# A change to a kernel

A Trainium2 kernel in raw Bass. Each change is traced through the code before it is run; then its result is given, and at the end why.

## The inputs

From the reference program:

~~~python
kernel_name = 'mk_perceiver_d2_seqx_r8_5d47d2'
~~~

The reference program's inputs, by name, type and shape:

~~~text
x: float32 [2, 128, 256]
ctx_2048: float32 [2, 2048, 256]
itok_BxS_0_1023: int32 [2, 128]
L0_xattn_W_kvc: float32 [256, 64]
L0_xattn_W_dq: float32 [256, 96]
L0_xattn_W_uq: float32 [96, 2048]
L0_xattn_W_qr: float32 [96, 1024]
L0_xattn_W_uk: float32 [64, 2048]
L0_xattn_W_kr: float32 [64, 64]
L0_xattn_W_uv: float32 [64, 2048]
L0_xattn_W_o: float32 [2048, 256]
L0_attn_W_in: float32 [1024, 256]
L0_attn_conv_w: float32 [512, 4]
L0_attn_conv_b: float32 [512]
L0_attn_W_x: float32 [160, 512]
L0_attn_W_dt: float32 [512, 128]
L0_attn_b_dt: float32 [512]
L0_attn_A_log: float32 [512, 16]
L0_attn_Dp: float32 [512]
L0_attn_W_out: float32 [256, 512]
L0_ffn_W1: float32 [1024, 256]
L0_ffn_W2: float32 [256, 1024]
L1_xattn_Wq: float32 [256, 256]
L1_xattn_bq: float32 [256]
L1_xattn_Wkv: float32 [256, 512]
L1_xattn_bkv: float32 [512]
L1_xattn_Wp: float32 [256, 256]
L1_xattn_bp: float32 [256]
L1_attn_weight_qkv: float32 [768, 256]
L1_attn_weight_out: float32 [256, 256]
L1_ffn_router_weight: float32 [8, 256]
L1_ffn_sh_gate: float32 [1024, 256]
L1_ffn_sh_up: float32 [1024, 256]
L1_ffn_sh_down: float32 [256, 1024]
L1_ffn_r_gate: float32 [128, 256]
L1_ffn_r_up: float32 [128, 256]
L1_ffn_r_down: float32 [256, 128]
~~~

## The kernel

This version passes the check below. Parts that the changes do not touch are left out, as marked.

~~~python
from contextlib import ExitStack
import concourse.bass as bass
from concourse import mybir
ALU = mybir.AluOpType
ACT = mybir.ActivationFunctionType
AX = mybir.AxisListType
F32 = mybir.dt.float32
BF16 = mybir.dt.bfloat16
F16 = mybir.dt.float16
U8 = mybir.dt.uint8
I32 = mybir.dt.int32
P = 128
B, L, D = 2, 128, 256
T = B * L
CH = D // P
NKEY = 2048
KEYS = B * NKEY
# ... lines 18 to 20 left out
H = 16
HD, KVC, QC, R = 128, 64, 96, 64
LOOKBACK = 8
WIN = LOOKBACK + 1
GQ = P // H
NG = T // GQ
GB = NG // B
GK = GQ * WIN
GK1 = GK + 1
# ... lines 30 to 35 stand in the diff
HW = D // H
PAIRS = H // 2
CK = 512
CT = CK // P
NC = KEYS // CK
KT = KEYS // P
# ... lines 42 to 52 stand in the diff
KT_AT = 25880
UNITS = B * H
def adds(c):
    per = NC // B
    return c // per * (per - 1) + max(c % per, 1)
class Chain:
    def __init__(self, engine, semaphore):
        self.engine, self.semaphore, self.n, self.off = engine, semaphore, 0, 0
    def __call__(self, ins):
# ... lines 62 to 68 stand in the diff
        def sem(name):
            return ctx.enter_context(nc.semaphore(name))
        def dram(name, shape, dt):
            return nc.dram_tensor(name, shape, dt).ap()
        ps = ctx.enter_context(nc.psum_tensor("ps", [P, 8, 512], F32))
        cst = sb("cst", [P, CST])
# ... lines 75 to 81 stand in the diff
        ln_st = sb("ln_st", [P, B, 6])
        ln_mv = sb("ln_mv", [P, B, 2])
        ln_ve = sb("ln_ve", [P, B])
        ln_rs = sb("ln_rs", [P, B])
        neghalf = sb("neghalf", [P, B])
        w1 = sb("w1", [P, W1])
        vrow = sb("vrow", [P, PAIRS, KT * 2 * HW], F16)
        arena = sb("arena", [P, ARENA])
        at = [0]
        def phase(start=0):
            at[0] = start
        def take(shape, dt=F32, rows=P):
            n = 1
            for s in shape:
                n *= s
            words = n if dt in (F32, I32) else (n + 1) // 2 if dt in (BF16, F16) else n // 4
            a = arena[0:rows, at[0]:at[0] + words]
            at[0] += words
            assert at[0] <= ARENA, (at[0], ARENA)
            if dt != F32:
                a = a.bitcast(dt)
            if len(shape) > 1:
                names = "abcd"[:len(shape)]
                a = a.rearrange(f"p ({' '.join(names)}) -> p {' '.join(names)}",
                                **{k: s for k, s in zip(names[1:], shape[1:])})
            return a
# ... lines 108 to 161 left out
        phase()
        kvm = take([NG, KVC], rows=1)
        taken = [0]
        def part(n):
# ... lines 166 to 172 stand in the diff
        conv_b, b_dt, dskip = part(ET), part(ET), part(ET)
        a_log = part(ET * DS).rearrange("p (t s) -> p t s", t=ET)
        w_kv = part(CH * 2 * D).rearrange("p (c n) -> p c n", c=CH)
        b_k, b_v = part(D), part(CH)
        assert taken[0] == W1
        phase()
        xpad = take([ET, B, LP])
        zT = take([ET * T])
        acc = take([ET, T])
# ... lines 182 to 188 stand in the diff
        dA = take([2, ET, T])
        dbx = take([2, ET, T])
        hst = take([2, ET * T])
        hc = take([2, ET, T])
        bcb = take([4, T])
        w2_at = at[0]
        w2 = take([W2])
        cx_at = at[0]
        cx = take([CT, D])
        cT = take([CH, CK])
        kmx = take([CT * H])
        krs = take([CT * H])
# ... lines 201 to 206 stand in the diff
        vT_at = at[0]
        vT = take([CH, KEYS])
        vmx = take([CH, NC + 1])
        vsc = sb("vsc", [P, CH])
# ... lines 211 to 213 left out
        vqb = take([CH, KEYS], BF16)
        w_f1 = w2[:, 0:CH * FF].rearrange("p (c n) -> p c n", c=CH)
        w_f2 = w2[:, CH * FF:CH * FF + FT * D].rearrange("p (c n) -> p c n", c=FT)
        phase()
        hq = take([FT, T])
# ... lines 219 to 235 stand in the diff
        b_q = take([D])
        w_p = take([CH, D])
        b_p = take([D])
        w3a = at[0] - w3_at
        ptr = take([4, 1024], F16)
# ... lines 241 to 279 left out
        pe_step = sem("pe_step")
# ... lines 281 to 295 left out
        ld_w1 = sem("ld_w1")
# ... lines 297 to 301 left out
        hc_made = sem("hc_made")
# ... lines 303 to 314 left out
        qT_sb = sem("qT_sb")
        qz_dve = sem("qz_dve")
        qz_pool = sem("qz_pool")
        s_read = sem("s_read")
        ld_w2 = sem("ld_w2")
        dt_sb = sem("dt_sb")
# ... lines 321 to 326 left out
        ptr_used = sem("ptr_used")
# ... lines 328 to 332 left out
        idx_ready = sem("idx_ready")
        got_rows = [sem(f"got_rows{k}") for k in range(2)]
# ... lines 335 to 345 stand in the diff
        identb_ready = sem("identb_ready")
        wq_made = sem("wq_made")
# ... lines 348 to 381 left out
        t_ps = sem("t_ps")
        ptr_sb = [sem(f"ptr_sb{k}") for k in range(2)]
# ... lines 384 to 420 left out
        def bank(k, at_, n, row=0, rows=P):
            return ps[row:row + rows, k, at_:at_ + n]
        block = ctx.enter_context(nc.Block())
        @block.sync
        def _(sp):
            sp.dma_start(seg_i[:, :], seg_d).then_inc(ld_seg, 16)
            sp.dma_start(xres[:, :, :], x_d).then_inc(ld_x, 16)
            sp.dma_start(cst[:, :], cst_d).then_inc(ld_cst, 16)
            sp.dma_start(segg_i[:, :], segrep_d).then_inc(ld_segg, 16)
            sp.dma_start(w0a[:, :], w0a_d).then_inc(ld_w0a, 16)
            sp.dma_start(w0q[:, :], w0q_d).then_inc(ld_w0q, 16)
            def chunk(c):
# ... lines 433 to 440 left out
            sp.dma_start(w0b[:, :], w0b_d).then_inc(ld_w0b, 16)
# ... lines 442 to 452 left out
            sp.dma_start(w1[:, :], w1_d).then_inc(ld_w1, 16)
# ... lines 454 to 456 left out
            def context(i):
                if i:
                    sp.wait_ge(cx_tr, i)
                sp.dma_start(cx[:, :, :], ctx_d[i * CK:(i + 1) * CK, :].rearrange("(p t) d -> p t d", t=CT)).then_inc(ld_cx, 16)
# ... lines 461 to 466 left out
            sp.dma_start(w2[:, :], w2_d).then_inc(ld_w2, 16)
            sp.wait_ge(dt_sb, 2)
            sp.dma_start(bc_scr.rearrange("s a t -> a s t"), bcT[0:2 * DS, :]).then_inc(st_bc, 16)
# ... lines 470 to 473 left out
            for i in range(1, NC):
                if i + 1 < NC:
                    context(i + 1)
# ... lines 477 to 482 stand in the diff
            for a in range(2 * CT):
                sp.dma_start(ks_scr.rearrange("h (j a p) -> a h j p", a=2 * CT, p=P)[a], ksT[a * H:(a + 1) * H, :, :])\
# ... lines 485 to 491 left out
            sp.dma_start(w3b, w3_d[:, w3a:W3]).then_inc(ld_w3b, 16)
            sp.wait_ge(vr_tr, 8)
            head_scales(1)
            for h in range(2, H):
                sp.wait_ge(s_read, 8 * (h - 2) + 8)
                head_scales(h)
            sp.wait_ge(y_ready, 2)
            sp.dma_start(out_d, xres[:, :, :]).then_inc(st_out, 16)
            sp.wait_ge(st_out, 16)
        @block.gpsimd
        def _(pool):
# ... lines 503 to 518 left out
            for p in range(PAIRS):
                pool.wait_ge(rq_ready, p + 1)
                r = rq[R:2 * R, p % 2]
                pool.tensor_tensor(qT[R:2 * R, :, 2 * p:2 * p + 2, :], r[:, 0].rearrange("p o (g i) -> p g o i", i=GQ),
                                   r[:, 1].rearrange("p o (g i) -> p g o i", i=GQ), ALU.add).then_inc(qr_sb, 1)
            pool.wait_ge(qr_sb, PAIRS)
            for c in range(NC):
                b, k = c * B // NC, c % (NC // B)
                pool.wait_ge(ld_cs[c % 2], 16 * (c // 2 + 1))
                if k == 0:
                    continue
                if k > 1:
# ... lines 531 to 536 stand in the diff
                if i:
# ... lines 538 to 561 stand in the diff
        def _(act):
            link = Chain(act, act_chain)
            def columns(k):
                act.wait_ge(ln_tr, k + 1)
# ... lines 566 to 571 stand in the diff
            for k in range(2):
                act.activation(w_qrs[0:QC, :, k * half:(k + 1) * half], w_qr[0:QC, :, (1 - k) * half:(2 - k) * half], ACT.Copy)\
                   .then_inc(wq_made, 1)
            act.wait_ge(pe_step, WABS)
            for n in range(2):
                act.activation(w_qall[0:QC, 8 * n:8 * n + 8, 0:KVC],
                               bank(n, 0, 512, 0, QC).rearrange("p (h k) -> p h k", h=8), ACT.Copy).then_inc(wabs_sb, 1)
# ... lines 579 to 582 left out
            act.activation(q_cT[0:QC, :], bank(7, 0, T, 0, QC), ACT.Copy).then_inc(qlat_sb, 1)
# ... lines 584 to 591 left out
            for p in range(PAIRS):
                act.wait_ge(qpair, p + 1)
                act.activation(qT[0:KVC, :, 2 * p:2 * p + 2, :],
                               bank(p % 2, 0, 512, 0, KVC).rearrange("p (o g i) -> p g o i", o=2, i=GQ),
                               ACT.Copy).then_inc(qa_sb, 1)
# ... lines 597 to 608 left out
            for n in range(6):
                act.wait_ge(kt_tr, n + 1)
                act.activation(kcat[:, n // 3, 3 * (n % 3):3 * (n % 3) + 3, :],
                               bank(4 + n % 2, 0, 3 * P).rearrange("p (j k) -> p j k", j=3), ACT.Copy).then_inc(kt_sb, 1)
# ... lines 613 to 622 left out
            for n in range(8):
                if n == 1:
                    act.wait_ge(pe_step, MTR)
                    act.activation(mT[:, :], bank(7, 8, B * CH), ACT.Copy, scale=1.0 / NKEY).then_inc(mtr_sb, 1)
# ... lines 627 to 631 left out
                act.activation(pT[0:GK1, 4 * n:4 * n + 4, :], bank(2 + n % 2, 0, 512, 0, GK1)
                               .rearrange("p (g r) -> p g r", g=4), ACT.Copy).then_inc(pt_sb, 1)
            columns(1)
            def context_columns(i):
# ... lines 636 to 638 left out
                for c in range(CH):
                    act.activation(cT[:, c, :], bank(c, 0, CK), ACT.Copy).then_inc(cT_sb, 1)
            act.wait_ge(ld_w1, 16)
            for m in range(4):
# ... lines 643 to 645 left out
                if m < 2:
                    act.activation(xpad[:, 2 * m:2 * m + 2, :, DC - 1:LP], bank(m, 0, 512)
                                   .rearrange("p (t b l) -> p t b l", t=2, b=B), ACT.Copy).then_inc(xz_sb, 1)
# ... lines 649 to 652 left out
                else:
                    act.activation(zT[:, (m - 2) * 512:(m - 1) * 512], bank(m, 0, 512), ACT.Copy).then_inc(xz_sb, 1)
            act.wait_ge(conv, 2)
            act.activation(th[:, :], acc.rearrange("p t n -> p (t n)"), ACT.Tanh, scale=0.5).then_inc(xc_tanh, 1)
            act.wait_ge(xz_sb, 6)
            act.activation(hst[:, 0, :], zT[:, :], ACT.Tanh, scale=0.5).then_inc(z_tanh, 1)
            link(act.activation(aneg[:, :, :], a_log, ACT.Exp))
            act.activation(aneg[:, :, :], aneg[:, :, :], ACT.Copy, scale=-1.0).then_inc(aneg_ready, 1)
# ... lines 661 to 667 stand in the diff
                if t % 2:
                    ins.then_inc(dlin_abs, 1)
            act.wait_ge(dlin_abs, 2)
            link(act.activation(th[:, :], th[:, :], ACT.Exp, scale=-1.0))
            act.activation(th[:, :], th[:, :], ACT.Ln, bias=1.0).then_inc(sp_ln, 1)
            act.wait_ge(aneg_ready, 1)
            act.wait_ge(delta_ready, 1)
            def decay(i, s):
                if i:
                    act.wait_ge(h_ready, 2 * i + s - 1)
# ... lines 678 to 686 left out
            def key_columns(i):
                act.wait_ge(kt_ps, i + 1)
                act.activation(kT[:, :, i * CK:(i + 1) * CK], bank(4, 0, 512).bitcast(BF16).rearrange("r (c k) -> r c k", c=CH),
                               ACT.Copy).then_inc(kT_sb, 1)
# ... lines 691 to 703 left out
            act.activation(ksT.rearrange("r j k -> r (j k)"), bank(4, 0, 512), ACT.Copy).then_inc(ksT_sb, 1)
            def rounded(n):
                v = vT[:, n // 2, (n % 2) * KEYS // 2:(n % 2 + 1) * KEYS // 2]
                act.activation(v, v, ACT.Identity, bias=cst[:, 529:530], scale=vrs[:, n // 2:n // 2 + 1]).then_inc(v_round, 1)
# ... lines 708 to 727 left out
            act.activation(qT2[:, :, L:T], bank(7, 0, L).bitcast(BF16).rearrange("r (c q) -> r c q", c=CH), ACT.Copy)\
               .then_inc(qT_sb, 1)
            for n in range(4, 8):
                value_rows(n)
            def probabilities(u):
# ... lines 733 to 754 stand in the diff
            columns(4)
            act.wait_ge(pe_step, Q_MADE)
            act.activation(q1[:, :], bank(2, 0, D), ACT.Copy, scale=HW ** -0.5).then_inc(q1_sb, 1)
            act.wait_ge(e2_arg, 1)
            act.activation(e2[:, :, :], s2[:, :, :], ACT.Exp).then_inc(e2_ready, 1)
            act.wait_ge(pe_step, VALUES_MADE)
            act.activation(orow[:, 0, :], bank(5, 0, D), ACT.Copy).then_inc(oa_rows, 1)
            act.wait_ge(pe_step, OA_TR)
            act.activation(oaT.rearrange("p c t -> p (c t)"), bank(3, 0, 512), ACT.Copy).then_inc(oa_cols, 1)
            columns(5)
            act.wait_ge(te_arg, 1)
            act.activation(te[:, :, :], te[:, :, :], ACT.Exp).then_inc(te_ready, 1)
# ... lines 767 to 772 left out
        def _(dve):
            link = Chain(dve, dve_chain)
            def normalise(k):
# ... lines 776 to 783 left out
                dve.tensor_scalar(ln_ve[:, :], ln_mv[:, :, 1], EPS, None, ALU.add).then_inc(ln_var, 1)
# ... lines 785 to 811 left out
            full = [P, NG, WIN, GQ]
# ... lines 813 to 816 left out
            for p in range(PAIRS):
# ... lines 818 to 827 left out
                dve.tensor_tensor(r[:, 1].rearrange("p o (b l) -> p o b l", b=B),
                                  bank(2 + p % 2, 0, 512, R, R).rearrange(split, o=2, b=B), sinb, ALU.mult).then_inc(rq_ready, 1)
            for n in range(6):
# ... lines 831 to 844 left out
                dve.tensor_tensor(krow[:, b, 3 * f:3 * f + 3, KVC:2 * KVC], r[:, 0], r[:, 1], ALU.add).then_inc(kr_sb, 1)
            for n in range(8):
                dve.wait_ge(scored, n + 1)
                dve.tensor_tensor(sc[:, 4 * n:4 * n + 4, 0:GK], bank(n % 2, 0, 4 * GK).rearrange("p (g k) -> p g k", g=4),
                                  mask[:, 4 * n:4 * n + 4, 0:GK], ALU.add).then_inc(sc_ps, 1)
# ... lines 850 to 860 left out
            for b in range(B):
# ... lines 862 to 868 left out
                dve.tensor_tensor(s, s, m.unsqueeze(2).broadcast_to([P, GB, GK1]), ALU.mult).then_inc(probs, 1)
# ... lines 870 to 883 left out
            dve.wait_ge(ld_w1, 16)
# ... lines 885 to 897 left out
            dve.tensor_scalar(xc[:, :], xc[:, :], 0.5, None, ALU.mult).then_inc(xc_ready, 1)
# ... lines 899 to 901 left out
            def scale_of(i):
# ... lines 903 to 907 left out
                dve.tensor_tensor(tq[:, :, :], k_ps2, krs.unsqueeze(2).broadcast_to([P, CT * H, HW]), ALU.mult).then_inc(k_scaled, 1)
# ... lines 909 to 927 left out
            dve.scalar_tensor_tensor(out=delta_f, in0=acc_f, scalar=0.0, in1=th[:, :], op0=ALU.max, op1=ALU.add)\
               .then_inc(delta_ready, 1)
            dve.wait_ge(delta_ready, 1)
            dve.tensor_tensor(u_f, delta_f, xc[:, :], ALU.mult).then_inc(u_ready, 1)
# ... lines 932 to 934 left out
            def scan(i, s):
                dve.wait_ge(dA_ready, 2 * i + s + 1)
                dve.wait_ge(dbx_ready, 2 * i + s + 1)
                dve.tensor_tensor_scan(hst[:, s, :], dA[:, s].rearrange("p t n -> p (t n)"),
                                       dbx[:, s].rearrange("p t n -> p (t n)"), 0.0, ALU.mult, ALU.add).then_inc(h_ready, 1)
# ... lines 940 to 946 stand in the diff
            def largest(i):
                dve.wait_ge(v_sb, 2 * i + 2)
                dve.tensor_reduce(vmx[:, :, i:i + 1], vT[:, :, i * CK:(i + 1) * CK], AX.X, ALU.max,
                                  apply_absolute_value=True).then_inc(vmx_made, 1)
            for i in range(NC):
# ... lines 952 to 958 left out
                if i + 1 < NC:
                    integers(i + 1)
            dve.wait_ge(vmx_made, NC)
# ... lines 962 to 968 stand in the diff
            ins.then_inc(gated, 1)
            dve.wait_ge(pe_step, MIX_OUT)
            dve.tensor_tensor(xres[:, :, :], bank(2, 0, 512).rearrange("p (b d) -> p b d", b=B), xres[:, :, :], ALU.add)\
               .then_inc(mix_add, 1)
            dve.wait_ge(mix_add, 1)
            def integer_values(n):
                half = slice((n % 2) * KEYS // 2, (n % 2 + 1) * KEYS // 2)
                dve.wait_ge(v_round, n + 1)
                dve.tensor_scalar(vqb[:, n // 2, half], vT[:, n // 2, half], MAGIC, QMAX, ALU.subtract, ALU.min).then_inc(vq_ready, 1)
            normalise(2)
            integer_values(0)
            for n in range(4):
# ... lines 981 to 984 left out
                dve.tensor_scalar(h2, h2, MAGIC, None, ALU.subtract).then_inc(ff_q, 1)
            def clipped_values(m):
                dve.wait_ge(vq_ready, 2 * m + 2)
                dve.tensor_scalar(vqb[:, m, :], vqb[:, m, :], -QMAX, None, ALU.max).then_inc(vq_clip, 1)
            integer_values(1)
            clipped_values(0)
            dve.wait_ge(pe_step, FF_OUT)
            dve.tensor_tensor(xres[:, :, :], ps[:, 4:6, 0:D], xres[:, :, :], ALU.add).then_inc(ff_add, 1)
# ... lines 993 to 1011 left out
            dve.tensor_copy(qT2[:, :, 0:L], bank(4, 0, L).bitcast(BF16).rearrange("r (c q) -> r c q", c=CH)).then_inc(qT_sb, 1)
            dve.wait_ge(qT_sb, 2)
            for h in range(2):
                dve.tensor_scalar(qz[0][:, h, :], qT2[:, 0, :], hmask[:, h:h + 1], None, ALU.mult).then_inc(qz_dve, 1)
            def maxima(u, c):
                h, b, slot = u // B, u % B, u % 3
# ... lines 1018 to 1022 left out
                dve.wait_ge(s_ps, 4 * u + c + 1)
                keys = slice(c * 1024, (c + 1) * 1024)
# ... lines 1025 to 1039 stand in the diff
            for unit in range(UNITS):
# ... lines 1041 to 1048 stand in the diff
            for b in range(B):
                ins = dve.tensor_tensor(onrm[:, b, :].rearrange("q (h d) -> q h d", d=HW),
                                        bank(7, 0, 512).rearrange("q (h b d) -> q b h d", h=H, b=B)[:, b],
                                        rz.rearrange("q (h b) -> q b h", b=B)[:, b].unsqueeze(2).broadcast_to([P, H, HW]), ALU.mult)
# ... lines 1053 to 1063 left out
            dve.tensor_tensor(s2[:, :, :], s2[:, :, :], m2.unsqueeze(1).broadcast_to([P, 2, H]), ALU.subtract).then_inc(e2_arg, 1)
# ... lines 1065 to 1076 left out
            dve.tensor_tensor(orow[:, 1, :], pv2[:, 0, :], pv2[:, 1, :], ALU.add).then_inc(oa_rows, 1)
# ... lines 1078 to 1084 left out
            dve.tensor_tensor(te[:, :, :], top[:, :, 0:2], top[:, :, 0:1].broadcast_to([P, B, 2]), ALU.subtract).then_inc(te_arg, 1)
# ... lines 1086 to 1090 left out
            for m in range(FT + 1):
# ... lines 1092 to 1094 left out
                dve.scalar_tensor_tensor(out=hT[:, m, :], in0=ga[:, m % 2, :], scalar=0.5, in1=bank(m % 4, T, T),
                                         op0=ALU.mult, op1=ALU.mult).then_inc(moe_h, 1)
# ... lines 1097 to 1099 left out
            for b in range(B):
                dve.scalar_tensor_tensor(out=xres[:, b, :], in0=bank(6, b * D, D), scalar=comb[:, b:b + 1], in1=xres[:, b, :],
                                         op0=ALU.mult, op1=ALU.add).then_inc(y_ready, 1)
        @block.tensor
        def _(pe):
# ... lines 1105 to 1180 left out
            def mean_column(b):
                pe.wait_ge(csum, adds((b + 1) * NC // B - 1))
# ... lines 1183 to 1250 left out
            pe.wait_ge(ld_w1, 16)
# ... lines 1252 to 1261 left out
            def keys(i):
                pe.wait_ge(cT_sb, 2 * i + 2)
# ... lines 1264 to 1270 stand in the diff
                            k = (2 * a + t) * P
                            mm = pe.matmul(bank(2 + a, t * D, D), cT[:, c, k:k + P], w_kv[:, c, 0:D],
                                           start=False, stop=(c == CH - 1), skip_group_check=True)
                mm.then_inc(k_ps, 1)
            def values_of(i, m):
                for c in range(CH):
                    mm = pe.matmul(bank(m, 0, CK), w_kv[:, c, D + m * P:D + (m + 1) * P], cT[:, c, :],
# ... lines 1278 to 1290 stand in the diff
            for t in range(ET):
                mm = pe.matmul(bank(5 + t // 2, (t % 2) * T, T), w_dt[:, t * P:(t + 1) * P], dtT[:, :], start=True, stop=True)
# ... lines 1293 to 1296 left out
            for n in range(2):
                pe.matmul(bank(6 + n, 0, 512), ident, acc.rearrange("p t n -> p (t n)")[:, n * 512:(n + 1) * 512],
                          start=True, stop=True)
            pe.wait_ge(dt_sb, 2)
            def read_rows(i):
                if i:
# ... lines 1303 to 1318 stand in the diff
                    pe.wait_ge(kT_sb, i)
                for c in range(CH):
                    for t in range(CT):
                        mm = pe.transpose(bank(4, 0, 512).bitcast(BF16)[:, (c * CT + t) * P:(c * CT + t + 1) * P],
# ... lines 1323 to 1328 stand in the diff
                key_columns(i)
# ... lines 1330 to 1343 stand in the diff
                for t in range(ET):
                    mm = pe.matmul(bank(2, b * D, D), acc[:, t, b * L:(b + 1) * L], w_out[:, t, :],
                                   start=(t == 0), stop=(t == ET - 1))
# ... lines 1347 to 1350 left out
            pe.wait_ge(v_sb, 2 * NC)
# ... lines 1352 to 1374 left out
            def value_rows(n):
                m, q = n // 4, n % 4
                pe.wait_ge(vq_clip, m + 1)
                if n >= 2:
                    pe.wait_ge(vr_sb, n - 1)
# ... lines 1380 to 1387 stand in the diff
            pe.wait_ge(qint_ready, 1)
            for b in range(B):
                for c in range(CH):
                    mm = pe.transpose(bank((4, 7)[b], 0, L).bitcast(BF16)[:, c * P:(c + 1) * P], qint[:, b, c * P:(c + 1) * P],
                                      identb[:, :])
            mm.then_inc(pe_step, 1)
            def scores(u, c):
# ... lines 1395 to 1400 left out
                if n >= 2:
                    pe.wait_ge(s_read, n - 1)
                for m in range(2):
                    k = c * 1024 + m * 512
# ... lines 1405 to 1416 stand in the diff
                    mm = pe.transpose(bank(4 + n % 3, k * P, P), words[:, w:w + P], ident)
# ... lines 1418 to 1428 stand in the diff
            for unit in range(2):
                for c in range(4):
                    scores(unit, c)
# ... lines 1432 to 1447 stand in the diff
                for b in range(B):
                    mm = pe.transpose(bank(4, c * T + b * L, P), onrm[:, b, c * P:(c + 1) * P], ident)
# ... lines 1450 to 1506 left out
def constants():
# ... lines 1508 to 1513 left out
    cst = np.zeros((P, CST), np.float32)
    cst[:, 0:128] = np.eye(P)
    cst[R:, 128:256] = rope[:L, 0:R].T
    cst[R:, 256:384] = rope[:L, R:].T
    cst[:, 384:512] = 1.0
    cst[:, 512:520] = np.where(np.arange(P)[:, None] % GQ == np.arange(GQ), 0.0, NEG)
# ... lines 1520 to 1525 stand in the diff
    import concourse.bacc as bacc
    from concourse.bass_utils import run_bass_kernel_spmd
    a = {k: np.asarray(v) for k, v in inputs.items()}
    def rows(w, n=P):
        return w.reshape(-1, n, w.shape[-1]).transpose(1, 0, 2).reshape(n, -1)
    def full(w):
        out = np.zeros((P, w.shape[1]), w.dtype)
        out[:w.shape[0]] = w
        return out
# ... lines 1535 to 1541 left out
    w0a = np.concatenate([
# ... lines 1543 to 1545 left out
        full(a["L0_xattn_W_kr"]),
    ], 1)
    w0q = np.concatenate([
        rows(a["L0_xattn_W_dq"]),
        np.concatenate([kvc, np.zeros_like(kvc)], 2).reshape(P, -1),
# ... lines 1551 to 1558 stand in the diff
    ], 1)
    w2 = np.concatenate([rows(a["L0_ffn_W1"].T), rows(a["L0_ffn_W2"].T)], 1)
    def beside(s, r):
        return np.concatenate([rows(s).reshape(P, CH, -1), rows(r).reshape(P, CH, -1)], 2).reshape(P, -1)
# ... lines 1563 to 1569 left out
    cst, rope = constants()
    arrays = {
        "x": a["x"].transpose(1, 0, 2),
        "seg": a["itok_BxS_0_1023"].T,
# ... lines 1574 to 1579 stand in the diff
    args = [nc.dram_tensor(k, v.shape, mybir.dt.from_np(v.dtype), kind="ExternalInput").ap() for k, v in arrays.items()]
    out = nc.dram_tensor("out", (P, B, D), F32, kind="ExternalOutput").ap()
    perceiver_kernel(nc, *args, out)
    r = run_bass_kernel_spmd(nc, [arrays], core_ids=[0])
    return np.asarray(r.results[0]["out"]).transpose(1, 0, 2)
~~~

## The check

Each version is built for the chip and then run in the instruction-level simulator with its race detector on. The run must end, and the outputs must be finite and agree with the reference within bounds. A version can fail by a data race, a semaphore race, a deadlock, NaN or inf, wrong values, a read of memory that it has not written, or a refusal by the build. The simulator fills memory that was never written with NaN and refuses most reads of bytes that still belong to an earlier tile. The race detector takes semaphore waits and drains, with what follows from them, as order. Queue order serves between TensorE's matmuls and transposes, except in the row-tile case below; on another engine it does not order a compute instruction's write after an earlier compute instruction's read, whatever the distance. It also counts as data races, when nothing orders them, two engines on one PSUM bank and 32-partition quadrant, reads included; two matmuls from different row tiles of one tiling mode into one bank and quadrant; and two Pool instructions in which different Q7 cores both read or both write the same 16 partitions, the cores being counted from each operand's start partition. A wait on an engine's compute instruction covers its earlier compute instructions. Most reads of SBUF or PSUM bytes last written under another tensor's name are refused, padding included.

## Change 1, to the kernel above

~~~diff
--- before.py
+++ after.py
@@ -30,6 +30,7 @@
 MLA_SCALE = float((HD + R) ** -0.5)
 DI, DS, DC, DR = 512, 16, 4, 128
 ET = DI // P
+S3 = 3 * 2 * DS
 LP = L + DC - 1
 FF = 1024
 FT = FF // P
@@ -42,11 +43,11 @@
 QMAX = 127.0
 LN255 = 5.541263545158426
 E = 8
-CST = 538
+CST = 570
 W0A = H * QC + H * KVC + D + R
 W0Q = CH * QC + CH * 2 * R + H * R
 W0B = H * KVC + H * D
-W1 = CH * 2 * DI + ET * (DR + 2 * DS) + DI + ET * D + ET * (DC + 3 + DS) + CH * 2 * D + D + CH
+W1 = CH * 2 * DI + ET * (DR + S3) + DI + ET * D + ET * (DC + 3 + DS) + CH * 2 * D + D + CH
 W2 = CH * FF + FT * D
 W3 = 2 * (CH * D + D) + CH * 3 * D + CH * D + 2 * CH * (FF + P) + (FT + 1) * D + CH * E
 ARENA = 40400
@@ -62,7 +63,7 @@
         self.n += 1
         ins.then_inc(self.semaphore, 1)
         self.engine.wait_ge(self.semaphore, self.off + self.n)
-def perceiver_kernel(nc, x_d, seg_d, segrep_d, ctx_d, rope_d, cst_d, w0a_d, w0q_d, w0b_d, w1_d, w2_d, w3_d, out_d):
+def perceiver_kernel(nc, x_d, seg_d, segrep_d, ctx_d, rope_d, cst_d, w0a_d, w0q_d, w0b_d, w1_d, w2_d, w3_d, fill_d, out_d):
     with ExitStack() as ctx:
         def sb(name, shape, dt=F32):
             return ctx.enter_context(nc.sbuf_tensor(name, shape, dt))
@@ -75,7 +76,9 @@
         ident, qcos, qsin = cst[:, 0:128], cst[:, 128:256], cst[:, 256:384]
         ones, negdiag, jidx = cst[:, 384:512], cst[:, 512:520], cst[:, 520:529]
         hmask = cst[:, 530:538]
+        selector = cst[:, 538:570]
         identb = sb("identb", [P, P], BF16)
+        selb = sb("selb", [P, 2 * DS], BF16)
         xres = sb("xres", [P, B, D])
         xn = sb("xn", [P, B, D])
         xnT = sb("xnT", [P, CH, T])
@@ -166,7 +169,7 @@
             taken[0] += n
             return w1[:, taken[0] - n:taken[0]]
         w_in = part(CH * 2 * DI).rearrange("p (c n) -> p c n", c=CH)
-        w_x = part(ET * (DR + 2 * DS)).rearrange("p (c n) -> p c n", c=ET)
+        w_x = part(ET * (DR + S3)).rearrange("p (c n) -> p c n", c=ET)
         w_dt = part(DI)
         w_out = part(ET * D).rearrange("p (c n) -> p c n", c=ET)
         conv_w = part(ET * DC).rearrange("p (t k) -> p t k", t=ET)
@@ -182,7 +185,7 @@
         th = take([ET * T])
         xc = take([ET * T])
         dtT = take([T])
-        bcT = take([T], rows=2 * DS)
+        bcT = take([T], rows=S3)
         delta = take([ET, T])
         u = take([ET, T])
         aneg = take([ET, DS])
@@ -201,6 +204,9 @@
         ksc = take([NC * CT * H])
         tq = take([CT * H, HW])
         kint = take([CT, D], BF16)
+        bk3 = take([D], BF16)
+        c3 = take([T], BF16)
+        rest3 = take([T])
         assert at[0] <= KT_AT
         phase(KT_AT)
         kT = take([CH, KEYS], BF16)
@@ -219,17 +225,18 @@
         aT = take([FT, T])
         assert at[0] <= w2_at
         phase()
-        s_sb = [take([KEYS]), take([KEYS]), w1[:, 0:KEYS]]
+        s_sb = [take([KEYS]), arena[:, w2_at:w2_at + KEYS], w1[:, 0:KEYS]]
+        p8 = take([2, KEYS * 2], U8)
         ksb = [take([KEYS]), take([KEYS])][::-1]
         zall = take([UNITS])
         mxs = take([3, 4])
         mx1 = take([3])
+        mx2 = take([3])
         nb = take([3])
         qsc = take([B * H])
+        neg1024 = take([P], F16)
         assert at[0] <= w2_at
-        phase(w2_at)
-        p8 = take([2, KEYS * 2], U8)
-        assert at[0] == cx_at
+        assert cx_at == w2_at + KEYS
         w3_at = cx_at
         phase(w3_at)
         w_q = take([CH, D])
@@ -335,11 +342,17 @@
         rq_ready = sem("rq_ready")
         qr_sb = sem("qr_sb")
         h_ready = sem("h_ready")
-        hc_used = sem("hc_used")
+        hc_used = [sem(f"hc_used{k}") for k in range(2)]
+        th_done = sem("th_done")
         delta_ready = sem("delta_ready")
         u_ready = sem("u_ready")
-        p8_set = sem("p8_set")
-        mx_ready = sem("mx_ready")
+        ld_p8 = sem("ld_p8")
+        neg_set = sem("neg_set")
+        bk3_part = sem("bk3_part")
+        bk3_ready = sem("bk3_ready")
+        c3_part = sem("c3_part")
+        c3_ready = sem("c3_ready")
+        mx_all = sem("mx_all")
         nb_ready = sem("nb_ready")
         ln_tr = sem("ln_tr")
         ln_cols = sem("ln_cols")
@@ -477,6 +490,9 @@
                 if 2 * i + 3 < DS:
                     inputs(2 * i + 2)
                     inputs(2 * i + 3)
+            sp.wait_ge(h_ready, DS)
+            sp.dma_start(p8.rearrange("p a n -> p (a n)").bitcast(F32), fill_d.partition_broadcast(P).rearrange("p o n -> p (o n)"))\
+              .then_inc(ld_p8, 16)
             sp.wait_ge(pe_step, MIX_OUT)
             sp.dma_start(arena[:, w3_at:w3_at + w3a], w3_d[:, 0:w3a]).then_inc(ld_w3a, 16)
             sp.wait_ge(ksT_sb, 1)
@@ -531,6 +547,30 @@
                     pool.wait_ge(csum, adds(c) - 1)
                 pool.tensor_tensor(csums[:, b], cs[:, 0] if k == 1 else csums[:, b], cs[:, c % 2], ALU.add).then_inc(csum, 1)
             root(1)
+            pool.wait_ge(ld_w1, 16)
+            pool.tensor_copy(bk3[0:S3, :], b_k[0:S3, :]).then_inc(bk3_part, 1)
+            pool.wait_ge(bk3_part, 1)
+            pool.tensor_tensor(rest3[0:S3, :], b_k[0:S3, :], bk3[0:S3, :], ALU.subtract).then_inc(bk3_part, 1)
+            pool.wait_ge(bk3_part, 2)
+            pool.tensor_copy(bk3[2 * DS:4 * DS, :], rest3[2 * DS:4 * DS, :]).then_inc(bk3_ready, 1)
+            pool.tensor_copy(bk3[4 * DS:S3, :], rest3[4 * DS:S3, :]).then_inc(bk3_part, 1)
+            pool.wait_ge(bk3_part, 3)
+            pool.tensor_tensor(rest3[4 * DS:S3, :], rest3[4 * DS:S3, :], bk3[4 * DS:S3, :], ALU.subtract).then_inc(bk3_part, 1)
+            pool.wait_ge(bk3_part, 4)
+            pool.tensor_copy(bk3[4 * DS:S3, :], rest3[4 * DS:S3, :]).then_inc(bk3_ready, 1)
+            pool.wait_ge(bk3_ready, 2)
+            pool.wait_ge(dt_sb, 2)
+            pool.tensor_copy(c3[0:S3, :], bcT[0:S3, :]).then_inc(c3_part, 1)
+            pool.wait_ge(c3_part, 1)
+            pool.tensor_tensor(rest3[0:S3, :], bcT[0:S3, :], c3[0:S3, :], ALU.subtract).then_inc(c3_part, 1)
+            pool.wait_ge(c3_part, 2)
+            pool.tensor_copy(c3[2 * DS:4 * DS, :], rest3[2 * DS:4 * DS, :]).then_inc(c3_ready, 1)
+            pool.tensor_copy(c3[4 * DS:S3, :], rest3[4 * DS:S3, :]).then_inc(c3_part, 1)
+            pool.wait_ge(c3_part, 3)
+            pool.tensor_tensor(rest3[4 * DS:S3, :], rest3[4 * DS:S3, :], c3[4 * DS:S3, :], ALU.subtract).then_inc(c3_part, 1)
+            pool.wait_ge(c3_part, 4)
+            pool.tensor_copy(c3[4 * DS:S3, :], rest3[4 * DS:S3, :]).then_inc(c3_ready, 1)
+            pool.wait_ge(c3_ready, 2)
             def input_of(i, s):
                 n = 2 * i + s
                 pool.wait_ge(ld_b[n % 4], 16 * (n // 4) + 16)
@@ -538,24 +578,40 @@
                     pool.wait_ge(h_ready, 2 * i)
                 pool.tensor_tensor(dbx[:, s], u[:, :, :], bcb[:, n % 4, :].unsqueeze(1).broadcast_to([P, ET, T]), ALU.mult)\
                     .then_inc(dbx_ready, 1)
+            def sum_of(i):
+                pool.wait_ge(hc_made, 2 * i + 2)
+                pool.wait_ge(hc_used[1], i + 1)
+                pool.tensor_tensor(th[:, :], th[:, :],
+                                   hc[:, 1].rearrange("p t n -> p (t n)"), ALU.add).then_inc(hc_used[1], 1)
+            pool.wait_ge(delta_ready, 1)
+            pool.memset(th[:, :], 0.0).then_inc(hc_used[1], 1)
             pool.wait_ge(u_ready, 1)
-            for i in range(NC):
-                for s in range(2):
-                    input_of(i, s)
+            input_of(0, 0)
+            input_of(0, 1)
+            for i in range(NC - 1):
+                input_of(i + 1, 0)
+                input_of(i + 1, 1)
+                sum_of(i)
             root(2)
             root(3)
-            pool.wait_ge(pe_step, FF_OUT)
-            pool.memset(p8.rearrange("p a n -> p (a n)").bitcast(F16), 1024.0).then_inc(p8_set, 1)
-            pool.wait_ge(qT_sb, 2)
-            for h in range(2, H):
+            pool.memset(neg1024[:, :], -1024.0).then_inc(neg_set, 1)
+            def exponent(u):
+                slot = u % 3
+                pool.wait_ge(s_read, 4 * u + 4)
+                chunk = [mxs[:, slot, c:c + 1] for c in range(4)]
+                pool.tensor_scalar(mx1[:, slot:slot + 1], chunk[0], chunk[1], chunk[2], ALU.max, ALU.max).then_inc(mx_all, 1)
+                pool.wait_ge(mx_all, 2 * u + 1)
+                pool.tensor_scalar(mx2[:, slot:slot + 1], mx1[:, slot:slot + 1], chunk[3], -1.0, ALU.max, ALU.mult).then_inc(mx_all, 1)
+                pool.wait_ge(mx_all, 2 * u + 2)
+                pool.tensor_scalar(nb[:, slot:slot + 1], mx2[:, slot:slot + 1], LN255, None, ALU.add).then_inc(nb_ready, 1)
+            def query_columns(h):
                 pool.tensor_scalar(qz[h // 8][:, h % 8, :], qT2[:, h // 8, :], hmask[:, h % 8:h % 8 + 1], None, ALU.mult)\
                     .then_inc(qz_pool, 1)
-            def exponent(u):
-                pool.wait_ge(mx_ready, u + 1)
-                pool.tensor_scalar(nb[:, u % 3:u % 3 + 1], mx1[:, u % 3:u % 3 + 1], -1.0, LN255, ALU.mult, ALU.add)\
-                    .then_inc(nb_ready, 1)
+            pool.wait_ge(qT_sb, 2)
             for unit in range(UNITS):
                 exponent(unit)
+                if unit + 2 < H:
+                    query_columns(unit + 2)
             root(4)
             root(5)
         @block.scalar
@@ -566,6 +622,7 @@
                 act.activation(xnT.rearrange("p c t -> p (c t)"), bank(7, 0, 512), ACT.Copy).then_inc(ln_cols, 1)
             act.wait_ge(ld_cst, 16)
             act.activation(identb[:, :], ident, ACT.Copy).then_inc(identb_ready, 1)
+            act.activation(selb[:, :], selector, ACT.Copy).then_inc(identb_ready, 1)
             act.wait_ge(ld_w0q, 16)
             act.activation(w_qall[0:QC, :, KVC:2 * KVC], w_qr[0:QC, :, :], ACT.Copy).then_inc(wq_made, 1)
             half = R // 2
@@ -661,7 +718,7 @@
             act.wait_ge(pe_step, DLAT)
             act.activation(dtT[:, :], bank(7, 0, T), ACT.Copy).then_inc(dt_sb, 1)
             act.wait_ge(pe_step, DBC)
-            act.activation(bcT[0:2 * DS, :], bank(4, T, T, 0, 2 * DS), ACT.Copy).then_inc(dt_sb, 1)
+            act.activation(bcT[0:S3, :], bank(4, T, T, 0, S3), ACT.Copy).then_inc(dt_sb, 1)
             act.wait_ge(pe_step, DLIN)
             for t in range(ET):
                 ins = act.activation(th[:, t * T:(t + 1) * T], bank(5 + t // 2, (t % 2) * T, T), ACT.Abs, bias=b_dt[:, t:t + 1])
@@ -733,22 +790,22 @@
                 act.wait_ge(nb_ready, u + 1)
                 if u >= 2:
                     act.wait_ge(t_ps, 4 * (u - 2) + 4)
-                out8 = p8[:, u % 2, :].rearrange("q (n w a e) -> q n a w e", w=P, a=2, e=2)
-                act.activation(out8[:, :, :, :, 0], s_sb[u % 3].rearrange("q (n a w) -> q n a w", a=2, w=P), ACT.Exp,
+                out8 = p8[:, u % 2, :].rearrange("q (k e) -> q k e", e=2)
+                act.activation(out8[:, :, 0], s_sb[u % 3], ACT.Exp,
                                bias=nb[:, u % 3:u % 3 + 1], accum_out=zall[:, u:u + 1]).then_inc(p_ready, 1)
             def columns16(u, c):
                 n = 4 * u + c
                 act.wait_ge(t_ps, n + 1)
                 if u:
                     act.wait_ge(ptr_used, n - 3)
-                act.activation(ptr[:, c, :], bank(4 + n % 3, 0, 512).bitcast(F16), ACT.Copy, bias=-1024.0).then_inc(ptr_sb[1], 1)
-            act.wait_ge(p8_set, 1)
+                act.activation(ptr[:, c, :].bitcast(F32), bank(4 + n % 3, 0, 512), ACT.Copy).then_inc(ptr_sb[1], 1)
+            act.wait_ge(ld_p8, 16)
             probabilities(0)
             for unit in range(UNITS):
                 if unit + 1 < UNITS:
                     probabilities(unit + 1)
-                columns16(unit, 1)
-                columns16(unit, 3)
+                for c in range(1, 4):
+                    columns16(unit, c)
             act.wait_ge(pe_step, ON_TR)
             for c in range(CH):
                 act.activation(onT[:, c, :], bank(4, c * T, T), ACT.Copy, scale=vsc[:, c:c + 1]).then_inc(on_cols, 1)
@@ -940,7 +997,7 @@
             def read_out(i, s):
                 dve.wait_ge(h_ready, 2 * i + s + 1)
                 if i:
-                    dve.wait_ge(hc_used, 2 * i + s - 1)
+                    dve.wait_ge(hc_used[s], i + s)
                 dve.wait_ge(c_ps, i + 1)
                 dve.tensor_tensor(hc[:, s], hst[:, s, :].rearrange("p (t n) -> p t n", t=ET),
                                   bank(5, s * T, T).unsqueeze(1).broadcast_to([P, ET, T]), ALU.mult).then_inc(hc_made, 1)
@@ -962,7 +1019,7 @@
             link(dve.tensor_reduce(vmx[:, :, NC:NC + 1], vmx[:, :, 0:NC], AX.X, ALU.max))
             link(dve.tensor_scalar(vsc[:, :], vmx[:, :, NC], 1.0 / QMAX, 1e-8, ALU.mult, ALU.max))
             dve.reciprocal(vrs[:, :], vsc[:, :]).then_inc(vsc_ready, 1)
-            dve.wait_ge(hc_used, 2 * NC)
+            dve.wait_ge(th_done, 1)
             for n in range(2):
                 ins = dve.scalar_tensor_tensor(out=acc_f[:, n * 512:(n + 1) * 512], in0=bank(6 + n, 0, 512), scalar=0.5,
                                                in1=zT[:, n * 512:(n + 1) * 512], op0=ALU.mult, op1=ALU.mult)
@@ -1025,15 +1082,11 @@
                 dve.tensor_tensor_reduce(s_sb[slot][:, keys], ps[:, 2 * (c % 2):2 * (c % 2) + 2, :].rearrange("p a n -> p (a n)"),
                                          ksb[h % 2][:, keys], qsc[:, b * H + h:b * H + h + 1], -3.0e38, ALU.mult, ALU.max,
                                          mxs[:, slot, c:c + 1]).then_inc(s_read, 1)
-                if c == 3:
-                    dve.wait_ge(s_read, 4 * u + 4)
-                    dve.tensor_reduce(mx1[:, slot:slot + 1], mxs[:, slot, :], AX.X, ALU.max).then_inc(mx_ready, 1)
-            def columns16(u, c):
-                n = 4 * u + c
-                dve.wait_ge(t_ps, n + 1)
+            def columns16(u):
+                dve.wait_ge(t_ps, 4 * u + 1)
                 if u:
-                    dve.wait_ge(ptr_used, n - 3)
-                dve.tensor_scalar(ptr[:, c, :], bank(4 + n % 3, 0, 512).bitcast(F16), -1024.0, None, ALU.add).then_inc(ptr_sb[0], 1)
+                    dve.wait_ge(ptr_used, 4 * u - 3)
+                dve.tensor_scalar(ptr[:, 0, :], bank(4 + 4 * u % 3, 0, 512).bitcast(F16), -1024.0, None, ALU.add).then_inc(ptr_sb[0], 1)
             for unit in range(2):
                 for c in range(4):
                     maxima(unit, c)
@@ -1041,8 +1094,8 @@
                 for c in range(4):
                     if unit + 2 < UNITS:
                         maxima(unit + 2, c)
-                    if c % 2 == 0:
-                        columns16(unit, c)
+                    if c == 1:
+                        columns16(unit)
             dve.wait_ge(ptr_used, 4 * UNITS)
             dve.wait_ge(p_ready, UNITS)
             link(dve.reciprocal(rz[:, :], zall))
@@ -1264,7 +1317,8 @@
                 if i:
                     pe.wait_ge(k_scaled, i)
                 for a in range(2):
-                    pe.matmul(bank(2 + a, 0, 2 * D), ones[0:1, :], b_k[0:1, :].unsqueeze(1).broadcast_to([1, 2, D]),
+                    pe.matmul(bank(2 + a, 0, 2 * D), selb[0:S3, 0:1].broadcast_to([S3, P]),
+                              bk3[0:S3, :].unsqueeze(1).broadcast_to([S3, 2, D]),
                               start=True, stop=False, skip_group_check=True)
                     for t in range(2):
                         for c in range(CH):
@@ -1278,13 +1332,15 @@
                                    start=(c == 0), stop=(c == CH - 1))
                 mm.then_inc(v_ps, 1)
             pe.wait_ge(xz_sb, 6)
+            pe.wait_ge(bk3_ready, 2)
+            pe.wait_ge(identb_ready, 2)
             keys(0)
             pe.wait_ge(xc_ready, 1)
             for c in range(ET):
                 mm = pe.matmul(bank(7, 0, T), w_x[:, c, 0:DR], xc[:, c * T:(c + 1) * T], start=(c == 0), stop=(c == ET - 1))
             mm.then_inc(pe_step, 1)
             for c in range(ET):
-                mm = pe.matmul(bank(4, T, T, 0, 2 * DS), w_x[:, c, DR:DR + 2 * DS], xc[:, c * T:(c + 1) * T],
+                mm = pe.matmul(bank(4, T, T, 0, S3), w_x[:, c, DR:DR + S3], xc[:, c * T:(c + 1) * T],
                                start=(c == 0), stop=(c == ET - 1))
             mm.then_inc(pe_step, 1)
             pe.wait_ge(dt_sb, 1)
@@ -1303,16 +1359,17 @@
                     pe.wait_ge(hc_made, 2 * i)
                 for s in range(2):
                     n = DS + 2 * i + s
-                    mm = pe.matmul(bank(5, s * T, T), ident[0:2 * DS, n:n + 1].broadcast_to([2 * DS, P]), bcT[0:2 * DS, :],
+                    mm = pe.matmul(bank(5, s * T, T), selb[0:S3, n:n + 1].broadcast_to([S3, P]), c3[0:S3, :],
                                    start=True, stop=True)
                 mm.then_inc(c_ps, 1)
-            def sums(i):
-                for s in range(2):
-                    pe.wait_ge(hc_made, 2 * i + s + 1)
-                    for n in range(2):
-                        mm = pe.matmul(bank(6 + n, 0, 512), ident, hc[:, s].rearrange("p t n -> p (t n)")[:, n * 512:(n + 1) * 512],
-                                       start=False, stop=True, skip_group_check=True)
-                    mm.then_inc(hc_used, 1)
+            def sum_of(i, s, rows):
+                pe.wait_ge(hc_made, 2 * i + s + 1)
+                for n in range(2):
+                    mm = pe.matmul(bank(6 + n, 0, 512), ident, rows[:, n * 512:(n + 1) * 512],
+                                   start=False, stop=True, skip_group_check=True)
+                return mm
+            def first_sum(i):
+                sum_of(i, 0, hc[:, 0].rearrange("p t n -> p (t n)")).then_inc(hc_used[0], 1)
             def key_columns(i):
                 pe.wait_ge(kint_ready, i + 1)
                 if i:
@@ -1323,6 +1380,7 @@
                                           kint[:, t, c * P:(c + 1) * P], identb[:, :])
                 mm.then_inc(kt_ps, 1)
             pe.wait_ge(acc_read, 1)
+            pe.wait_ge(c3_ready, 2)
             read_rows(0)
             for i in range(NC - 1):
                 turned(i + 1)
@@ -1330,14 +1388,17 @@
                 keys(i + 1)
                 values_of(i + 1, 0)
                 values_of(i + 1, 1)
-                sums(i)
+                first_sum(i)
                 read_rows(i + 1)
             key_columns(NC - 1)
             pe.wait_ge(kT_sb, NC)
             for j in range(NC // 2):
                 mm = pe.transpose(bank(4, j * P, P), ksc[:, j * P:(j + 1) * P], ident)
             mm.then_inc(ks_ps, 1)
-            sums(NC - 1)
+            pe.wait_ge(hc_used[1], NC)
+            sum_of(NC - 2, 1, th)
+            first_sum(NC - 1)
+            sum_of(NC - 1, 1, hc[:, 1].rearrange("p t n -> p (t n)")).then_inc(th_done, 1)
             pe.wait_ge(gated, 1)
             pe.wait_ge(k_scaled, NC)
             for b in range(B):
@@ -1380,8 +1441,9 @@
                 else:
                     pe.wait_ge(ff_add, 1)
                 for t in range(8):
-                    k = (8 * q + t) * P
-                    mm = pe.transpose(bank(5 + n % 2, 0, 512).bitcast(BF16)[:, t * P:(t + 1) * P], vqb[:, m, k:k + P], identb[:, :])
+                    k = (8 * q + t - t % 2) * P + t % 2
+                    mm = pe.transpose(bank(5 + n % 2, 0, 512).bitcast(BF16)[:, t * P:(t + 1) * P], vqb[:, m, k:k + 2 * P - 1:2],
+                                      identb[:, :])
                 mm.then_inc(vr_tr, 1)
             for n in range(4):
                 value_rows(n)
@@ -1405,12 +1467,17 @@
                     mm = pe.matmul(bank(2 * (c % 2) + m, 0, 512), qz[h // 8][:, h % 8, b * L:(b + 1) * L], kT[:, h // 8, k:k + 512],
                                    start=True, stop=True)
                 mm.then_inc(s_ps, 1)
+            def evicted(n):
+                if n % 4 == 0:
+                    pe.wait_ge(ptr_sb[0], n // 4 + 1)
+                else:
+                    pe.wait_ge(ptr_sb[1], 3 * (n // 4) + n % 4)
             def turned_over(u, c):
                 if c == 0:
                     pe.wait_ge(p_ready, u + 1)
                 n = 4 * u + c
                 if n >= 3:
-                    pe.wait_ge(ptr_sb[(n - 3) % 2], (n - 3) // 2 + 1)
+                    evicted(n - 3)
                 words = p8[:, u % 2].bitcast(F32)
                 for k in range(4):
                     w = (4 * c + k) * P
@@ -1418,11 +1485,13 @@
                 mm.then_inc(t_ps, 1)
             def weighted(u, c):
                 h, n = u // B, 4 * u + c
-                pe.wait_ge(ptr_sb[n % 2], n // 2 + 1)
+                evicted(n)
                 for k in range(4):
                     for par in range(2):
                         t = 2 * (4 * c + k) + par
                         v = t * 2 * HW + (h % 2) * HW
+                        if c:
+                            pe.matmul(bank(7, u * HW, HW), neg1024[:, :], vrow[:, h // 2, v:v + HW], start=False, stop=False)
                         mm = pe.matmul(bank(7, u * HW, HW), ptr[:, c, k * 2 * P + par:(k + 1) * 2 * P:2],
                                        vrow[:, h // 2, v:v + HW], start=(t == 0), stop=(t == KT - 1))
                 mm.then_inc(ptr_used, 1)
@@ -1432,16 +1501,15 @@
                     if unit == 0:
                         value_rows(4 + c)
             pe.wait_ge(vr_sb, 8)
+            pe.wait_ge(neg_set, 1)
             for unit in range(UNITS):
                 for c in range(4):
                     if unit + 2 < UNITS:
                         scores(unit + 2, c)
                     turned_over(unit, c)
-                    if c >= 2:
-                        weighted(unit, c - 2)
-                    elif unit:
-                        weighted(unit - 1, c + 2)
-            for c in range(2, 4):
+                    if unit:
+                        weighted(unit - 1, c)
+            for c in range(4):
                 weighted(UNITS - 1, c)
             pe.wait_ge(on_rows, 1)
             for c in range(CH):
@@ -1520,6 +1588,7 @@
     cst[:, 520:529] = np.arange(WIN)
     cst[:, 529] = MAGIC
     cst[:, 530:538] = np.arange(P)[:, None] // HW == np.arange(H // 2)
+    cst[:, 538:570] = np.arange(P)[:, None] % (2 * DS) == np.arange(2 * DS)
     return cst, rope
 def kernel(**inputs):
     import numpy as np
@@ -1551,8 +1620,10 @@
         full(qr.reshape(QC, -1)),
     ], 1)
     w0b = np.concatenate([uv.transpose(2, 1, 0).reshape(P, -1), rows(a["L0_xattn_W_o"])], 1)
+    w_x = a["L0_attn_W_x"]
+    x_rows = np.concatenate([w_x[:DR], w_x[DR:], w_x[DR:], w_x[DR:]])
     w1 = np.concatenate([
-        rows(a["L0_attn_W_in"].T), rows(a["L0_attn_W_x"].T), a["L0_attn_W_dt"].T, rows(a["L0_attn_W_out"].T),
+        rows(a["L0_attn_W_in"].T), rows(x_rows.T), a["L0_attn_W_dt"].T, rows(a["L0_attn_W_out"].T),
         rows(a["L0_attn_conv_w"]), rows(a["L0_attn_conv_b"][:, None]), rows(a["L0_attn_b_dt"][:, None]),
         rows(a["L0_attn_Dp"][:, None]), rows(a["L0_attn_A_log"]), rows(a["L1_xattn_Wkv"]),
         over(a["L1_xattn_bkv"][:D]), rows(a["L1_xattn_bkv"][D:, None]),
@@ -1574,6 +1645,7 @@
         "segg": np.broadcast_to(seg.T[None], (H, GQ, NG)).reshape(P, NG),
         "context": a["ctx_2048"].reshape(KEYS, D),
         "rope": rope, "cst": cst, "w0a": w0a, "w0q": w0q, "w0b": w0b, "w1": w1, "w2": w2, "w3": w3,
+        "fill": np.full((1, 2 * KEYS), 1024.0, np.float16).view(np.float32),
     }
     arrays = {f"in_{k}": np.ascontiguousarray(v) for k, v in arrays.items()}
     nc = bacc.Bacc("TRN2", target_bir_lowering=False, num_devices=1)
~~~

### Trace

1. Hunks in order.
- S3 = 96. CST 538 to 570. W1 grows by ET·64 = 256 words. Argument `fill_d` added.
- `selector` view of cst, tensor `selb` bf16. `w_x` wider, `bcT` with 96 rows, new `bk3`, `c3`, `rest3` before KT_AT.
- `s_sb[1]` moves to w2_at; `p8` moves into the low arena; `mx2`, `neg1024` added.
- Semaphores: `hc_used` becomes a pair; `th_done`, `ld_p8`, `neg_set`, `bk3_*`, `c3_*`, `mx_all` added; `p8_set`, `mx_ready` removed.
- SP: fill DMA into p8 after `h_ready` 16.
- Pool: three-way bf16 splits, `th` as accumulator, exponent maxima, interleaved query columns.
- ACT: selb, wider bcT copy, plain exp layout, three `columns16` per unit on raw fp32.
- DVE: `hc_used[s]`, `th_done`, one `columns16` per unit.
- PE: bf16 bias and row selection, half of the sums from `th`, value columns with stride 2, `neg1024` correction, delayed `weighted`.
- Host: selector constants, repeated W_x rows, `fill`.

2. Arena layout of the recurrence phase, in words from `phase()`. LP = 131, ET = 4, B = 2, T = 256. xpad 4·2·131 = 1048, so 0..1048. zT 1048..2072. acc 2072..3096. th 3096..4120. xc 4120..5144. dtT ..5400. bcT ..5656. delta ..6680. u ..7704. aneg ..7768. dA ..9816. dbx ..11864. hst ..13912. hc ..15960. bcb ..16984 = w2_at. W2 = 4096, so cx_at = 21080, and `assert cx_at == w2_at + KEYS` holds with KEYS = 4096.
Then cx ..22104, cT ..23128, kmx and krs ..23256, ksc ..23768, tq ..24792, kint ..25304, bk3 ..25432, c3 ..25560, rest3 ..25816. That is below KT_AT = 25880, so the assert passes.

3. Layout of the attention phase: s_sb[0] 0..4096. `p8 = take([2, KEYS * 2], U8)` is 16384 bytes = 4096 words, so 4096..8192. ksb follows, 8192..16384. p8 therefore lies over the last 24 words of th (4096..4120), all of xc, dtT, bcT, delta, u, aneg, and dA 7768..8192.

4. Is the fill DMA late enough for each of these? It waits `sp.wait_ge(h_ready, DS)`, that is, 16 scans finished.
- dA: its readers are the scans, done.
- u, delta, aneg: each scan waits for dA_ready and dbx_ready, so decays and inputs precede it; done.
- bcT: read by the Pool splits before the first input, and by the SP store of bc_scr. The loads of the scratch feed bcb; the line that waits st_bc is left out, but the inputs depend on it.
- xc: its use with dskip is among left-out lines; it feeds matmuls before the scans.
- th: this needs a closer look, since the change gives it a new life.

5. th's accesses now: Pool `memset(th)` after delta_ready, then `sum_of(i)` for i = 0..6, each reading and writing th whole, and PE `sum_of(NC - 2, 1, th)` after `hc_used[1]` reaches 8 (1 memset + 7 sums). The PE reads `rows[:, n * 512:(n + 1) * 512]`; n = 1 covers th words 512..1024, arena 3608..4120, including 4096..4120.
Last trips: Pool issues input_of(7,0), input_of(7,1), then sum_of(6). scan(7,1) waits dbx_ready 16, which input_of(7,1) gives; it has no dependence on sum_of(6). So h_ready = 16 does not imply that sum_of(6) ran, let alone the PE read.
The PE reads th after key_columns(7), kT_sb 8 and the ks transposes. No SP wait names hc_used[1], th_done or gated before the fill. The following `sp.wait_ge(pe_step, MIX_OUT)` stands after the DMA, too late for it.

6. Could another path order them? DVE might wait for the Pool before scan(7,1): `read_out(i,s)` waits `hc_used[s]` at i + s; for i = 7, s = 1 that is 8, i.e. sum_of(6) done. But read_out(7,1) itself first waits h_ready 16, so it comes after the scan that releases the SP. read_out(6,1) waits 7, sum_of(5). Nothing carries the PE read back before scan(7,1): sum_of(6,1,th) waits for all seven Pool sums, the last of which waits hc_made 14 and nothing later. Even if the Pool sum happened to be ordered, the PE read of th is followed by th_done, which only the DVE awaits. The DMA write of 4096..4120 is unordered with the PE read. This is a data race on every run, and the fill would put 1024.0 halves into the last 24 columns of the accumulated sum.

7. Remaining places. hc_used[0]: first_sum gives i + 1; read_out(i,0) waits i, fine. hc_used[1]: the memset gives 1, read_out(1,1) waits 2 = sum_of(0). Pool sum_of(0) waits hc_made 2, PE is not in that path, so no cycle. Last slot: sum_of(7,1) reads hc[1] after hc_made 16.

8. bk3 splits: starts at partitions 0, 32, 64, with waits between each dependent pair. selb[0:96, 0:1] sums rows 0, 32, 64, giving b_k's three parts, provided `over` fills the rows of b_k; that host line is left out. c3 likewise, with n = 16 + 2i + s choosing a C row in each copy.

9. Probabilities: fp16 pair for word j is keys 2j, 2j+1 of bytes; transposed word blocks w hold adjacent key pairs, and value rows take stride 2 starting at t % 2, consistent: t = 2(4c+k)+par against `(8q + t - t%2)·P + t%2`. Raw 1024 + p is kept for c ≥ 1 and cancelled by neg1024 with the same rows. The start matmul is at c = 0, where no correction is issued. Each slice of bank 7 keeps its group. evicted(n): n = 5 gives ptr_sb[1] ≥ 4, matching ACT's fourth copy. DVE's bank 4 + 4u % 3 agrees with 4 + n % 3.

10. Pool exponent(u): s_read 4u+4, mx_all 2u+1 and 2u+2, nb_ready u+1. PE's scores(2) needs qz from query_columns(3) only after exponent(1), so there is no cycle. The fill operand is (1, 4096) fp32 to 4096 words, legal for an HWDGE DMA without a cast. SBUF cannot be totalled from the printed lines; growth is about 1.2 KB.

11. Weighing: build and waits appear sound on the printed lines. The certain fault is the SP fill of p8 against th's tail at 4096..4120, still read by the PE and possibly the Pool. The forecast is a data race reported there, ahead of any wrong value.

Verdict before the run: it fails with a data race (chance of passing: 4 in 100).

### Result

The version failed with a data race.

~~~text
RaceCondition: Single-core race (core 0)
WRITE(arena) without proper synchronization with prior op READ(arena) which is PE instruction #636, but this WRITE is only synchronized with PE instructions through #614. The current op is SDMA packets on HWDGE queue of SP (qSPDynamicHW) engines 0,1,2,3,4,5,6,7,8,9,10,11,12,13,14,15 (#54 on engine 0).
Prior Instruction I-3192 :  PE Matmult out=[dt.float32@ps_set+3584:[[4096, 128], [1, 512]]] in=[dt.float32@arena_set+3608:[[40400, 128], [1, 512]], dt.float32@cst_set:[[570, 128], [1, 128]]] start_tensor_calc=False stop_tensor_calc=True tile_size=(128, 128) tile_position=(0, 0) 
Current Instruction I-141 :  SP DMACopy wait:S[h_ready]>=16 out=[dt.float32@arena_set+4096:[[40400, 128], [1, 4096]]] in=[dt.float32@in_fill_set:[[0, 128], [1, 4096]]] queue=qSPDynamicHW mode=Copy oob_is_err=True cce_op=AluOpType.bypass single_packet=False ant_dge_precooked=True  update:S[ld_p8]+=16
~~~

## Trying a fix

Steps 5 and 6 of the trace found this. The message's SP DMACopy, with only `h_ready` at 16, writes arena words from 4096. PE instruction #636 reads 512 words from 3608, `th`'s second half, and SP's wait covers PE only through #614. SP must wait for `th_done`.

~~~diff
--- before.py
+++ after.py
@@ -492,4 +492,5 @@
                     inputs(2 * i + 3)
             sp.wait_ge(h_ready, DS)
+            sp.wait_ge(th_done, 1)
             sp.dma_start(p8.rearrange("p a n -> p (a n)").bitcast(F32), fill_d.partition_broadcast(P).rearrange("p o n -> p (o n)"))\
               .then_inc(ld_p8, 16)
~~~

`th_done` rises with the PE's last sum, later than its read of `th`, and that read had waited for all seven Pool sums. No cycle arises: the PE reaches this point without the fill, and only `probabilities` needs `ld_p8`. FFN tensors `hq` and `aT` end at word 4096, clear of `p8`. The remaining risk is the attention phase, which the stopped run never reached: Pool maxima, `neg1024` and the left-out waits there. Chance of passing: 84 in 100.

The patched version passed the check.

The run confirms that waiting for `th_done` closes the race; nothing was run on a chip. The patch cures the fault and gives up only overlap of the fill with the last sums. "SP must wait for `th_done`" is too strong: issuing the fill after `MIX_OUT`, or starting `p8` 24 words higher, would also clear `th`. The latter leaves `h_ready` to guard the other tenants, which no run tested. The kept `h_ready` wait is implied.

## Why change 1 failed

The rule is the check's own: a DMA's write must be ordered after every compute instruction's earlier read of the same words, by semaphore waits, drains and what follows from them. A wait on an engine's compute instruction covers that engine's earlier compute instructions, with whatever those had waited for, and not its later ones. `scan(7, 1)` gives the sixteenth `h_ready` without waiting for Pool's last add into `th`. That pair is likely open too.

Before the change `th` was not used for the sums, and `p8` lay at `w2_at`, set by Pool only after `FF_OUT`. A chip is exposed too: the Trainium skill's architecture page says that engines synchronize only through semaphores and calls unsynchronized concurrent access to the same memory a real hazard.

The trace in hindsight. The forecast was right. Step 5 decided it, with the layout of steps 2 and 3.

Step 10 is false in "PE's scores(2) needs qz from query_columns(3)". `scores(2)` has h = 2 // B = 1, whose `qz` the DVE makes; the first Pool-made one is h = 2, used by `scores(4)`, and `query_columns(2)` follows `exponent(0)`.

Step 7's "PE is not in that path" is false too: `hc_made` 2 comes from `read_out(0, 1)`, which waits for `c_ps` 1, incremented by the PE's `read_rows(0)`. There is still no cycle, because `read_rows(0)` waits for nothing that `sum_of(0)` gives.

Step 6's "the fill would put 1024.0 halves" holds only if the DMA lands first; that was not run. Step 4's closing of `xc` and of the `bcT` store, and step 8's filling of `b_k`, rested on left-out lines. The patched version supports the closures of steps 7 to 10 under the simulator only. It issues the fill later, so it does not test step 4's claim that `h_ready` 16 is late enough for the other tenants.

To carry over. When a buffer is moved over a region whose tenant has gained a new use, add up both ranges in words and check that the wait before the new write covers the tenant's last reader and last writer on each engine, not only the stage that used to end the region's life.
